# A change to a kernel

A Trainium2 kernel in Tile for eight cores. Each change is traced through the code before it is run; then its result is given, and at the end why.

## The inputs

From the reference program:

~~~python
kernel_name = 'mk_vit_tower_d1_tok_img1024_r4_e381e9'
~~~

The reference program's inputs, by name, type and shape, before any split over the cores:

~~~text
x: bfloat16 [64, 3, 96, 96]
L0_tok_W: bfloat16 [256, 768]
L0_tok_b: bfloat16 [256]
L0_tok_cls_token: bfloat16 [1, 1, 256]
L0_tok_pos_embedding: bfloat16 [1, 37, 256]
L0_attn_Wq: bfloat16 [256, 1024]
L0_attn_bq: bfloat16 [1024]
L0_attn_Wk: bfloat16 [256, 1024]
L0_attn_bk: bfloat16 [1024]
L0_attn_Wv: bfloat16 [256, 1024]
L0_attn_bv: bfloat16 [1024]
L0_attn_Wo: bfloat16 [1024, 256]
L0_attn_bo: bfloat16 [256]
L0_ffn_q_node_w: bfloat16 [15, 256]
L0_ffn_q_node_b: bfloat16 [15]
L0_ffn_q_w1: bfloat16 [16, 256, 64]
L0_ffn_q_b1: bfloat16 [16, 64]
L0_ffn_q_w2: bfloat16 [16, 64, 256]
L0_ffn_q_b2: bfloat16 [16, 256]
L0_ffn_k_node_w: bfloat16 [15, 256]
L0_ffn_k_node_b: bfloat16 [15]
L0_ffn_k_w1: bfloat16 [16, 256, 64]
L0_ffn_k_b1: bfloat16 [16, 64]
L0_ffn_k_w2: bfloat16 [16, 64, 256]
L0_ffn_k_b2: bfloat16 [16, 256]
L0_ffn_v_node_w: bfloat16 [15, 256]
L0_ffn_v_node_b: bfloat16 [15]
L0_ffn_v_w1: bfloat16 [16, 256, 64]
L0_ffn_v_b1: bfloat16 [16, 64]
L0_ffn_v_w2: bfloat16 [16, 64, 256]
L0_ffn_v_b2: bfloat16 [16, 256]
~~~

## The kernel

This version passes the check below.

~~~python
import concourse.bass as bass
import concourse.tile as tile
from concourse import mybir
from concourse.masks import make_identity
from concourse.kernels.custom_comms.mesh import tile_mesh_allgather_device
BF = mybir.dt.bfloat16
F32 = mybir.dt.float32
I32 = mybir.dt.int32
AF = mybir.ActivationFunctionType
OP = mybir.AluOpType
AX = mybir.AxisListType
CORES = ("core_a", "core_b", "hbm")
FFN = ("q", "k", "v")
EPS = 1e-5
MAGIC, K1, K2 = float(0x5F1FFFF9), 2.38924456, 0.703952253
def input_shard_spec():
    return {"x": (CORES, None, None, None)}
def kernel(tc, ins, outs):
    nc = tc.nc
    out = outs[0][:]
    ins = {k: v[:] for k, v in ins.items()}
    vec, act, pe, pool, sp = nc.vector, nc.scalar, nc.tensor, nc.gpsimd, nc.sync
    p = "L0_tok_", "L0_attn_", "L0_ffn_"
    W, Wb, cls, pos = (ins[p[0] + n] for n in ("W", "b", "cls_token", "pos_embedding"))
    A = {n: ins[p[1] + n] for n in ("Wq", "bq", "Wk", "bk", "Wv", "bv", "Wo", "bo")}
    Fi = {f: {n: ins[f"{p[2]}{f}_{n}"] for n in ("node_w", "node_b", "w1", "b1", "w2", "b2")} for f in FFN}
    with tc.sbuf_pool(name="const", bufs=1) as cp, tc.sbuf_pool(name="work", bufs=2) as wp, \
            tc.psum_pool(name="ps", bufs=8) as pp:
        def psum(shape, dt, name):
            return pp.tile(shape, dt, name=name, tag="ps")
        xs = [cp.tile([72, 1536], BF, name=f"xs{h}") for h in range(2)]
        Ws = cp.tile([128, 2, 768], BF, name="Ws")
        rows = cp.tile([18, 128], BF, name="rows")
        posr = cp.tile([39, 256], BF, name="posr")
        zx = cp.tile([128, 512], BF, name="zx")
        ident = cp.tile([128, 128], BF, name="ident")
        vec.memset(zx[:], 0.0)
        dummy = cp.tile([128, 1], F32, name="dummy")
        act.activation(dummy[:], zx[:, 0:1], AF.Exp)
        make_identity(nc, ident[:])
        def xload(h):
            sp.dma_start(out=xs[h][:], in_=ins["x"][4 * h:4 * h + 4].rearrange("b c (hp ph) w -> (b c hp) (ph w)", ph=16))
        xload(0)
        for t in range(2):
            sp.dma_start(out=Ws[:, t], in_=W[128 * t:128 * t + 128, :])
        xload(1)
        act.dma_start(out=posr[0:37, :], in_=pos[0])
        act.dma_start(out=posr[37:38, :], in_=Wb.unsqueeze(0))
        act.dma_start(out=posr[38:39, :], in_=cls[0])
        sel = cp.tile([39, 3, 37], BF, name="sel")
        pool.memset(sel[:], 0.0)
        pool.affine_select(out=sel[:], in_=sel[:], pattern=[[0, 3], [-1, 37]], compare_op=OP.not_equal, fill=1.0, base=0, channel_multiplier=1)
        pool.affine_select(out=sel[:, :, 1:37], in_=sel[:, :, 1:37], pattern=[[0, 3], [0, 36]], compare_op=OP.not_equal, fill=1.0, base=-37, channel_multiplier=1)
        pool.affine_select(out=sel[:, :, 0:1], in_=sel[:, :, 0:1], pattern=[[0, 3], [0, 1]], compare_op=OP.not_equal, fill=1.0, base=-38, channel_multiplier=1)
        ident32 = cp.tile([128, 128], F32, name="ident32")
        pool.tensor_copy(ident32[:], ident[:])
        ones = cp.tile([128, 128], F32, name="ones")
        pool.memset(ones[:], 1.0 / 256.0)
        bc = cp.tile([128, 128], F32, name="bc")
        pool.memset(bc[:], 0.5 * K2 / 32.0)
        gm = cp.tile([128, 4], F32, name="gm")
        pool.memset(gm[:], 0.0)
        for k in range(4):
            pool.memset(gm[32 * k:32 * k + 32, k:k + 1], 1.0)
        H = range(2)
        xT = [cp.tile([128, 3, 8, 37], BF, name=f"xT{f}") for f in H]
        xhi = [cp.tile([128, 2, 8, 37], BF, name=f"xhi{l}") for l in range(2)]
        xlo = [cp.tile([128, 2, 8, 37], BF, name=f"xlo{l}") for l in range(2)]
        k32 = cp.tile([128, 8, 296], F32, name="k32")
        h2 = cp.tile([128, 2, 8, 37], F32, name="h2")
        hidv = [cp.tile([128, 8, 4, 64], BF, name=f"hidv{h}") for h in H]
        q2 = [cp.tile([128, 2, 175], BF, name=f"q2_{h}") for h in H]
        P = [cp.tile([128, 2, 128], BF, name=f"P{h}") for h in H]
        for f in H:
            vec.memset(xT[f][:, :, :, 0:1], 0.0)
        def rowload(q, a, b, src):
            q.dma_start(out=rows[a:b, :], in_=src.rearrange("(t p) -> t p", p=128))
        rowload(sp, 0, 8, A["bq"])
        rowload(sp, 8, 16, A["bk"])
        rowload(sp, 16, 18, A["bo"])
        Wt = {n: cp.tile([128, 2, 1024], BF, name=n) for n in ("Wq", "Wk", "Wv")}
        sp.dma_start(out=Wt["Wv"][:], in_=A["Wv"].rearrange("(c p) n -> p c n", p=128))
        bvb = cp.tile([128, 1024], BF, name="bvb")
        sp.dma_start(out=bvb[:], in_=A["bv"].partition_broadcast(128))
        for n in ("Wq", "Wk"):
            sp.dma_start(out=Wt[n][:], in_=A[n].rearrange("(c p) n -> p c n", p=128))
        nws = cp.tile([45, 256], BF, name="nws")
        nbs = cp.tile([45, 1], BF, name="nbs")
        b1s = cp.tile([128, 3, 8], BF, name="b1s")
        b2x = cp.tile([128, 3, 256], BF, name="b2x")
        M = [cp.tile([128, 3, 4, 64], BF, name=f"M{h}") for h in H]
        dif = cp.tile([128, 15], F32, name="dif")
        mhalf = cp.tile([128, 1], F32, name="mhalf")
        pool.memset(mhalf[:], -0.5)
        Wo = cp.tile([128, 8, 256], BF, name="Wo")
        sp.dma_start(out=Wo[:], in_=A["Wo"].rearrange("(t p) n -> p t n", p=128))
        w1, w2 = {}, {}
        for f in FFN:
            w1[f] = cp.tile([128, 2, 1024], BF, name=f"w1{f}")
            w2[f] = cp.tile([128, 8, 256], BF, name=f"w2{f}")
        def w1load(f):
            for c in range(2):
                sp.dma_start(out=w1[f][:, c, :].rearrange("p (l h) -> p l h", l=16),
                             in_=Fi[f]["w1"][:, c * 128:(c + 1) * 128, :].rearrange("l p h -> p l h"))
        def w2load(f):
            sp.dma_start(out=w2[f][:], in_=Fi[f]["w2"].rearrange("l h o -> (l h) o").rearrange("(p j) o -> p j o", j=8))
        w1load("q")
        WT = cp.tile([128, 6, 256], BF, name="WT")
        rT = cp.tile([128, 18], F32, name="rT")
        hh = cp.tile([128, 2, 8, 37], F32, name="hh")
        def warm(n):
            d = psum([128, 512], F32, "warm")
            for _ in range(n):
                pe.matmul(d[:], lhsT=zx[:, 0:128], rhs=zx[:], start=True, stop=True)
        xp = [[cp.tile([72, 6, 8, 16], BF, name=f"xp{h}{f}", tag=f"xp{h}{f}") for f in H] for h in H]
        def relay(h):
            xv = xs[h][:].rearrange("p (ph w) -> p ph w", w=96)
            for hf in range(2):
                vec.tensor_copy(xp[h][hf][:], xv[:, hf * 8:(hf + 1) * 8, :].rearrange("p a (w b) -> p w a b", w=6))
        def xtrans(h):
            for hf in range(2):
                pt = psum([128, 6, 72], BF, "pt")
                for w in range(6):
                    pe.transpose(pt[:, w, :].rearrange("p (c b q) -> p b c q", c=3, b=4), xp[h][hf][:, w].rearrange("p a b -> p (a b)"), ident[0:72, 0:72])
                dst = xT[hf][:, :, 4 * h:4 * h + 4, 1:37].rearrange("p c b (q w) -> p c b q w", w=6)
                (act.copy if h or hf else vec.tensor_copy)(dst, pt[:].rearrange("p w (c b q) -> p c b q w", c=3, q=6))
        def wtrans(t):
            for k in range(0, 6, 3):
                wps = psum([128, 3, 128], BF, "wps")
                for m in range(3):
                    pe.transpose(wps[:, m, :], Ws[:, t, (k + m) * 128:(k + m + 1) * 128], ident[:])
                (act.copy, vec.tensor_copy)[k // 3](WT[:, k:k + 3, t * 128:(t + 1) * 128], wps[:])
        tiles = [(0, 3), (3, 3), (6, 2)]
        rows_of = [37 * n for _, n in tiles]
        def feat(x, g):
            a, n = tiles[g]
            return x[:, a:a + n, :].rearrange("p i n -> p (i n)")
        def embed(g):
            T = rows_of[g]
            ps = psum([128, 256], F32, "eps")
            for hf in range(2):
                for c in range(3):
                    pe.matmul(ps[0:T], lhsT=feat(xT[hf][:, c], g), rhs=WT[:, 2 * c + hf, :], start=c + hf == 0, stop=False)
            pe.matmul(ps[0:T], lhsT=sel[:].rearrange("p i n -> p (i n)")[:, 0:T], rhs=posr[:], start=False, stop=True)
            return ps
        hs = [wp.tile([128, 256], F32, name=f"hs{g}", bufs=1) for g in range(3)]
        def hsave(g, ps):
            T = rows_of[g]
            act.copy(hs[g][0:T], ps[0:T])
        def ln1(g, ps):
            T = rows_of[g]
            st = wp.tile([128, 6], F32, name="bst")
            mv, v, r = (wp.tile([128, n], F32, name=f"l{n}", tag=f"l{k}") for k, n in enumerate((2, 1, 1)))
            vec.bn_stats(st[0:T], ps[0:T])
            vec.bn_aggr(mv[0:T], st[0:T])
            vec.tensor_scalar(v[0:T], mv[0:T, 1:2], EPS, None, OP.add)
            pool.tensor_tensor(r[0:T], v[0:T], mhalf[0:T], OP.pow)
            return g, ps, mv, r
        def ln1a(g, ps, mv, r):
            T = rows_of[g]
            xh = wp.tile([128, 256], F32, name="xh")
            vec.tensor_scalar(xh[0:T], ps[0:T], mv[0:T, 0:1], r[0:T], OP.subtract, OP.mult)
            return xh
        def trans(g, src, name):
            T = rows_of[g]
            tp = psum([128, 2, 128], F32, name)
            for c in range(2):
                pe.transpose(tp[:, c, 0:T], src[0:T, c * 128:(c + 1) * 128], ident32[0:T, 0:T])
            return tp[:, :, 0:T].rearrange("p c (i n) -> p c i n", n=37)
        def ln1b(g, tv):
            a, n = tiles[g]
            act.copy(xhi[0][:, :, a:a + n, :], tv)
            vec.tensor_tensor(xlo[0][:, :, a:a + n, :], tv, xhi[0][:, :, a:a + n, :], OP.subtract)
        def hcopy(g, tv):
            a, n = tiles[g]
            act.copy(hh[:, :, a:a + n, :], tv)
        def smalls():
            rps = psum([128, 18], BF, "rps")
            pe.transpose(rps[:], rows[:], ident[0:18, 0:18])
            vec.tensor_copy(rT[:], rps[:])
        lnt = {}
        sqs = [cp.tile([128, 2, 4, 37], F32, name=f"sq{h}") for h in H]
        def square(h, t):
            act.activation(sqs[h][:, t], h2[:, t, 4 * h:4 * h + 4], AF.Square)
        def ln2_stats(h):
            src = [h2[:, t, 4 * h:4 * h + 4] for t in range(2)]
            sq = sqs[h]
            st = psum([128, 2, 37], F32, "st")
            for s in range(2):
                for t in range(2):
                    for k in range(4):
                        rhs = sq[:, t, k] if s else src[t][:, k]
                        pe.matmul(st[32 * k:32 * k + 32, s], lhsT=ones[:, 0:32], rhs=rhs, start=t == 0, stop=t == 1, tile_position=(0, 32 * k))
            mb = psum([128, 4, 37], F32, "mb")
            for t in range(2):
                pe.matmul(mb[:], lhsT=ones[:], rhs=src[t], start=t == 0, stop=t == 1)
            m2 = wp.tile([128, 37], F32, name="sm")
            act.activation(m2[:], st[:, 0], AF.Square)
            lnt[h] = src, st, mb, m2
        def ln2_chain(h):
            src, st, mb, m2 = lnt[h]
            v, y, t1 = (wp.tile([128, 37], F32, name=f"s{n}") for n in "vyt")
            yb = wp.tile([128, 4, 37], F32, name="yb")
            R = wp.tile([128, 4, 37], F32, name="R")
            vec.scalar_tensor_tensor(v[:], st[:, 1], EPS, m2[:], OP.add, OP.subtract)
            vec.tensor_scalar(y[:].bitcast(I32), v[:].bitcast(I32), -0.5, MAGIC, OP.mult, OP.add)
            vec.tensor_tensor(t1[:], y[:], y[:], OP.mult)
            vec.tensor_tensor(t1[:], t1[:], v[:], OP.mult)
            vec.scalar_tensor_tensor(y[:], t1[:], K1, y[:], OP.subtract, OP.mult)
            vec.scalar_tensor_tensor(t1[:], y[:], K2 * K2, y[:], OP.mult, OP.mult)
            vec.tensor_tensor(t1[:], t1[:], v[:], OP.mult)
            vec.tensor_tensor(yb[:], y[:].unsqueeze(1).to_broadcast([128, 4, 37]), gm[:].unsqueeze(2).to_broadcast([128, 4, 37]), OP.mult)
            vec.scalar_tensor_tensor(R[:], t1[:].unsqueeze(1).to_broadcast([128, 4, 37]), 3.0, yb[:], OP.subtract, OP.mult)
            return R
        def ln2_center(h):
            src, st, mb, m2 = lnt[h]
            hc = wp.tile([128, 2, 4, 37], F32, name="hc")
            for t in range(2):
                vec.tensor_tensor(hc[:, t], src[t], mb[:], OP.subtract)
            return hc
        def ln2_apply(h, R, hc):
            bps = psum([128, 4, 37], F32, "bps")
            pe.matmul(bps[:], lhsT=bc[:], rhs=R[:], start=True, stop=True)
            d = slice(4 * h, 4 * h + 4)
            for t in range(2):
                vec.tensor_tensor(hc[:, t], hc[:, t], bps[:], OP.mult)
                act.copy(xhi[1][:, t, d], hc[:, t])
            for t in range(2):
                vec.tensor_tensor(xlo[1][:, t, d], hc[:, t], xhi[1][:, t, d], OP.subtract)
        q32 = cp.tile([128, 8, 8, 37], F32, name="q32")
        s32 = [cp.tile([128, 8, 4, 37], F32, name=f"s32_{e}") for e in range(2)]
        def qk():
            for t in range(8):
                for nm in ("Wq", "Wk"):
                    ps = psum([128, 8, 37], F32, "qps")
                    n = 0
                    for c in range(2):
                        for xx in (xhi, xlo):
                            pe.matmul(ps[:], lhsT=Wt[nm][:, c, t * 128:(t + 1) * 128], rhs=xx[0][:, c], start=n == 0, stop=n == 3)
                            n += 1
                    if nm == "Wq":
                        act.activation(q32[:, t], ps[:], AF.Identity, bias=rT[:, t:t + 1])
                    else:
                        vec.tensor_scalar(k32[:, t], ps[:].rearrange("p i n -> p (i n)"), rT[:, 8 + t:9 + t], None, OP.add)
                if t in (3, 5, 7):
                    scores(t - 3)
                if t in (5, 7):
                    attnv(t - 5)
            scores(6)
        def scores(t0):
            ps = [psum([128, 2, 4, 37], F32, f"sps{e}") for e in range(2)]
            for t in range(t0, t0 + 2):
                for pr in range(4):
                    for i in range(2):
                        a = (2 * pr + i) * 37
                        for e in range(2):
                            r = slice(64 * e, 64 * e + 64)
                            pe.matmul(ps[e][64 * i:64 * i + 37, t - t0, pr, :], lhsT=k32[r, t, a:a + 37], rhs=q32[r, t, 2 * pr + i, :], start=True, stop=True)
            for e in range(2):
                act.activation(s32[e][0:37, t0:t0 + 2], ps[e][0:37], AF.Copy, scale=0.125)
                vec.tensor_scalar(s32[e][64:101, t0:t0 + 2], ps[e][64:101], 0.125, None, OP.mult)
        vd = [cp.tile([128, 1024], F32, name=f"vd{g}", tag=f"vd{g}") for g in range(3)]
        v32 = [cp.tile([128, 1024], F32, name=f"v32_{pr}") for pr in range(4)]
        def vproj(g, us=(0, 1)):
            T = rows_of[g]
            for u in us:
                ps = psum([128, 512], F32, "vps")
                n = 0
                for c in range(2):
                    for xx in (xhi, xlo):
                        pe.matmul(ps[0:T], lhsT=feat(xx[0][:, c], g), rhs=Wt["Wv"][:, c, u * 512:(u + 1) * 512], start=n == 0, stop=n == 3)
                        n += 1
                vec.tensor_tensor(vd[g][0:T, u * 512:(u + 1) * 512], ps[0:T], bvb[0:T, u * 512:(u + 1) * 512], OP.add)
        def vmove(g):
            a, n = tiles[g]
            for k in range(n):
                b = a + k
                if k or b % 2:
                    sp.dma_start(out=v32[b // 2][64 * (b % 2):64 * (b % 2) + 37, :], in_=vd[g][37 * k:37 * k + 37, :])
        def values(b):
            for g, (a, n) in enumerate(tiles):
                if a == b and b % 2 == 0:
                    return vd[g][0:37]
            return v32[b // 2][64 * (b % 2):64 * (b % 2) + 37]
        ohi = cp.tile([128, 8, 8, 37], BF, name="ohi")
        olo = cp.tile([128, 8, 8, 37], BF, name="olo")
        def attnv(t0):
            ps = [psum([128, 2, 4, 37], F32, f"ops{i}") for i in range(2)]
            for t in range(t0, t0 + 2):
                for pr in range(4):
                    for i in range(2):
                        for e in range(2):
                            r = slice(64 * i, 64 * i + 37)
                            c0 = (2 * t + e) * 64
                            pe.matmul(ps[i][64 * e:64 * e + 64, t - t0, pr, :], lhsT=values(2 * pr + i)[:, c0:c0 + 64], rhs=s32[e][r, t, pr, :], start=True, stop=True)
            for i in range(2):
                hi, lo = (o[:, t0:t0 + 2].rearrange("p t (pr i) n -> p t pr i n", i=2)[:, :, :, i] for o in (ohi, olo))
                act.copy(hi, ps[i][:])
                vec.tensor_tensor(lo, ps[i][:], hi, OP.subtract)
        wops = {}
        def wo(h, c, ts):
            if ts[0] == 0:
                wops[h, c] = psum([128, 4, 37], F32, "wops")
            ps = wops[h, c]
            for t in ts:
                for o in (ohi, olo):
                    pe.matmul(ps[:], lhsT=Wo[:, t, c * 128:(c + 1) * 128], rhs=o[:, t, 4 * h:4 * h + 4, :], start=t == 0 and o is ohi, stop=t == 7 and o is olo)
            if ts[-1] == 7:
                vec.scalar_tensor_tensor(h2[:, c, 4 * h:4 * h + 4], ps[:], rT[:, 16 + c:17 + c], hh[:, c, 4 * h:4 * h + 4], OP.add, OP.add)
                square(h, c)
        nwT = cp.tile([128, 2, 45], BF, name="nwT")
        nb = cp.tile([45, 1], F32, name="nb")
        b1c = cp.tile([128, 3, 8], F32, name="b1c")
        paths = cp.tile([45, 3, 128], BF, name="paths")
        def node_setup():
            tps = psum([45, 3, 128], BF, "tps")
            for i in range(3):
                pe.transpose(tps[:, i], tt[:, i], ident[:])
            act.copy(paths[:], tps[:])
            nps = psum([128, 2, 46], BF, "nps")
            for c in range(2):
                pe.transpose(nps[:, c, 0:45], nws[:, c * 128:(c + 1) * 128], ident[0:45, 0:45])
            act.copy(nwT[:], nps[:, :, 0:45])
            pool.tensor_scalar(nb[:], nbs[:], -1.0, None, OP.mult)
            pool.tensor_copy(b1c[:], b1s[:])
        def branches(h):
            ps = psum([45, 4, 37], F32, "sp")
            n = 0
            for xx in (xhi, xlo):
                for c in range(2):
                    pe.matmul(ps[:], lhsT=nwT[:, c, :], rhs=xx[1][:, c, 4 * h:4 * h + 4], start=n == 0, stop=n == 3)
                    n += 1
            b = wp.tile([45, 4, 37], BF, name="bits")
            vec.tensor_scalar(b[:], ps[:], nb[:], None, OP.is_ge)
            return b
        def mask(h, i, b):
            ps = psum([128, 4, 37], F32, "mps")
            pe.matmul(ps[:], lhsT=paths[:, i], rhs=b[:], start=True, stop=True)
            vec.tensor_scalar(M[h][:, i, :, 0:37], ps[:], thr[:], None, OP.is_ge)
        k2 = [cp.tile([128, 2, 4, 37], BF, name=f"k2_{h}") for h in H]
        v2 = [cp.tile([128, 256], BF, name=f"v2_{pr}") for pr in range(4)]
        def up(h, i, on_dve=(2, 6), hooks={}):
            f = FFN[i]
            if f == "v":
                hid = hidv[h][:, :, :, 0:37]
            else:
                hid = wp.tile([128, 8, 4, 37], BF, name="hid")[:]
            rl = wp.tile([128, 8, 4, 37], BF, name="rl")
            w1v = w1[f][:].rearrange("p c (q j) -> p c q j", j=8)
            for j in range(8):
                ps = psum([128, 4, 37], F32, "hps")
                for c in range(2):
                    pe.matmul(ps[:], lhsT=w1v[:, c, :, j], rhs=xhi[1][:, c, 4 * h:4 * h + 4], start=c == 0, stop=c == 1)
                if j in on_dve:
                    vec.tensor_scalar(rl[:, j], ps[:], b1c[:, i, j:j + 1], 0.0, OP.add, OP.max)
                else:
                    act.activation(rl[:, j], ps[:], AF.Relu, bias=b1c[:, i, j:j + 1])
                if j in hooks:
                    hooks[j](hid, rl)
            return hid, rl
        def domask(h, i, hr, js=(0, 4)):
            hid, rl = hr
            for j in js:
                m = M[h][:, i, :, 0:37].unsqueeze(1).to_broadcast([128, 4, 4, 37])
                vec.tensor_tensor(hid[:, j:j + 4], rl[:, j:j + 4], m, OP.mult)
        def down(h, i, hr):
            f = FFN[i]
            hid = hr[0]
            for c in range(2):
                ps = psum([128, 4, 37], F32, "ups")
                pe.matmul(ps[:], lhsT=b2x[:, i, c * 128:(c + 1) * 128], rhs=M[h][:, i, :, 0:37], start=True, stop=False)
                for j in range(8):
                    pe.matmul(ps[:], lhsT=w2[f][:, j, c * 128:(c + 1) * 128], rhs=hid[:, j], start=False, stop=j == 7)
                act.copy(q2[h][:, c, 0:148] if f == "q" else k2[h][:, c].rearrange("p i n -> p (i n)"), ps[:].rearrange("p i n -> p (i n)"))
        def downv(h, q, hook=None):
            s2 = slice(2 * q, 2 * q + 2)
            ps = psum([128, 256], F32, "u2ps")
            pe.matmul(ps[:], lhsT=M[h][:, 2, s2, :].rearrange("p i n -> p (i n)"), rhs=b2x[:, 2, :], start=True, stop=False)
            for j in range(8):
                pe.matmul(ps[:], lhsT=hidv[h][:, j, s2, :].rearrange("p i n -> p (i n)"), rhs=w2["v"][:, j, :], start=False, stop=j == 7)
                if j == 4 and hook:
                    hook()
            (act.copy if q == 0 else vec.tensor_copy)(v2[2 * h + q][:], ps[:])
        def softmax(h):
            ps = psum([128, 2, 37], F32, "s2ps")
            for q in range(2):
                for i in range(2):
                    a = (2 * q + i) * 37
                    for c in range(2):
                        pe.matmul(ps[64 * i:64 * i + 64, q, :], lhsT=q2[h][:, c, a:a + 64], rhs=k2[h][:, c, 2 * q + i, :], start=c == 0, stop=c == 1)
            mx = wp.tile([128, 2], F32, name="mx")
            vec.tensor_reduce(mx[:], ps[:], AX.X, OP.max)
            sh = wp.tile([128, 2, 37], F32, name="sh", bufs=1)
            vec.tensor_tensor(sh[:], ps[:], mx[:].unsqueeze(2).to_broadcast([128, 2, 37]), OP.subtract)
            E = es2[h] = wp.tile([128, 2, 37], F32, name="E")
            act.activation(E[:], sh[:], AF.Exp, scale=1.0 / 16.0)
        es2, ris = {}, {}
        def softsum(h):
            ri = ris[h] = wp.tile([128, 2], F32, name="ri")
            vec.tensor_reduce(ri[:], es2[h][:], AX.X, OP.add)
            vec.reciprocal(ri[:], ri[:])
        def softnorm(h):
            for i in range(2):
                r = slice(64 * i, 64 * i + 64)
                vec.tensor_tensor(P[h][r, :, 64 * i:64 * i + 37], es2[h][r], ris[h][r].unsqueeze(2).to_broadcast([64, 2, 37]), OP.mult)
        def ptrans(h):
            PT = wp.tile([128, 2, 2, 37], BF, name="PT")
            tp = psum([128, 2, 2, 64], BF, "ptp")
            for q in range(2):
                pe.transpose(tp[:, q].rearrange("p i n -> p (i n)"), P[h][:, q, :], ident[:])
            vec.tensor_copy(PT[:], tp[:, :, :, 0:37])
            return PT
        ov = out.rearrange("(r hf pr i) n d -> hf pr (i n) r d", r=8, hf=2, pr=2)
        late = [cp.tile([37, 8, 256], BF, name=f"late{i}") for i in range(2)]
        every = {}
        hres = cp.tile([74, 2, 256], F32, name="hres")
        def h2trans():
            tp = psum([74, 2, 256], F32, "tp")
            for q in range(2):
                for c in range(2):
                    pe.transpose(tp[:, q, c * 128:(c + 1) * 128], h2[:, c, 2 * q:2 * q + 2, :].rearrange("p i n -> p (i n)"), ident32[:])
            return tp
        ops = {}
        def residual(h, q):
            op = ops[h, q] = psum([74, 256], F32, "fps")
            a = 4 * h + 2 * q
            for c in range(2):
                pe.matmul(op[:, c * 128:(c + 1) * 128], lhsT=h2[:, c, a:a + 2, :].rearrange("p i n -> p (i n)"), rhs=ident32[:], start=c == 0, stop=False)
        mines = {(h, q): cp.tile([74, 256], BF, name=f"mine{h}{q}") for h in H for q in range(2)}
        def final(h, PT, q):
            op = ops[h, q] if h else psum([74, 256], F32, "fps")
            pe.matmul(op[:], lhsT=PT[:, q].rearrange("p i n -> p (i n)"), rhs=v2[2 * h + q][:], start=not h, stop=True)
            if not h:
                vec.tensor_tensor(mines[h, q][:], op[:], hres[:, q], OP.add)
            else:
                (act.copy, vec.tensor_copy)[q](mines[h, q][:], op[:])
        def last(cc):
            for i in range(2):
                inc = cc.remote_dma_broadcast_einops(late[i][:], mines[1, 1][37 * i:37 * i + 37, :], remote_sem=cc.sems[3 + i], repeat="R P F -> S P R F")
                cc.wait_inc(cc.sems[3 + i], inc, acquire=[late[i][:]])
                sp.dma_start(out=ov[1, 1][37 * i:37 * i + 37], in_=late[i][:])
        def send(cc, h, q):
            inc = cc.remote_dma_broadcast_einops(every[h, q][:], mines[h, q][:], remote_sem=cc.sems[2 * h + q], repeat="R P F -> S P R F")
            cc.wait_inc(cc.sems[2 * h + q], inc, acquire=[every[h, q][:]])
            sp.dma_start(out=ov[h, q], in_=every[h, q][:])
        with tc.manual_schedule(engines={mybir.EngineType.PE, mybir.EngineType.DVE, mybir.EngineType.Activation, mybir.EngineType.Pool, mybir.EngineType.SP}):
            warm(5)
            relay(0)
            xtrans(0)
            wtrans(0)
            wtrans(1)
            relay(1)
            es = [embed(0)]
            ln = [ln1(0, es[0])]
            xtrans(1)
            xh = [ln1a(*ln[0])]
            hsave(0, es[0])
            es.append(embed(1))
            xt = [trans(0, xh[0], "xtp")]
            ln.append(ln1(1, es[1]))
            ln1b(0, xt[0])
            es.append(embed(2))
            xh.append(ln1a(*ln[1]))
            hsave(1, es[1])
            vproj(0, (0,))
            xt.append(trans(1, xh[1], "xtp"))
            ln.append(ln1(2, es[2]))
            ln1b(1, xt[1])
            vproj(0, (1,))
            xh.append(ln1a(*ln[2]))
            hsave(2, es[2])
            w2load("q")
            vmove(0)
            w1load("k")
            xt.append(trans(2, xh[2], "xtp"))
            ln1b(2, xt[2])
            vproj(1)
            vmove(1)
            w2load("k")
            vproj(2)
            vmove(2)
            w1load("v")
            w2load("v")
            for g in range(3):
                hcopy(g, trans(g, hs[g], "htp"))
            smalls()
            pool.memset(b2x[:], 0.0)
            for d in range(4):
                n = 2 ** d
                pool.iota(dif[:, n - 1:2 * n - 1], [[-128, n]], base=0, channel_multiplier=n, allow_small_or_imprecise_dtypes=True)
            ge = [cp.tile([128, 15], F32, name=f"ge{k}") for k in range(3)]
            tt = cp.tile([128, 3, 45], BF, name="tt")
            thr = cp.tile([128, 1], F32, name="thr")
            pool.memset(tt[:], 0.0)
            for k, lim in enumerate((0.0, 64.0, 128.0)):
                pool.tensor_scalar(ge[k][:], dif[:], lim, None, OP.is_ge)
            pool.tensor_tensor(ge[0][:], ge[0][:], ge[2][:], OP.add)
            pool.tensor_scalar(ge[1][:], ge[1][:], 2.0, None, OP.mult)
            for i in range(3):
                pool.tensor_tensor(tt[:, i, 15 * i:15 * i + 15], ge[1][:], ge[0][:], OP.subtract)
            pool.tensor_scalar(ge[2][:], tt[:, 0, 0:15], 0.0, None, OP.max)
            for h in H:
                pool.memset(q2[h][:, :, 148:175], 0.0)
                pool.memset(P[h][:], 0.0)
                pool.memset(M[h][:], 0.0)
                for j in range(8):
                    pool.memset(hidv[h][:, j, :, 37:64], 0.0)
            vec.tensor_reduce(thr[:], ge[2][:], AX.X, OP.add)
            for i, f in enumerate(FFN):
                sp.dma_start(out=nws[15 * i:15 * i + 15, :], in_=Fi[f]["node_w"])
                sp.dma_start(out=nbs[15 * i:15 * i + 15, :], in_=Fi[f]["node_b"].unsqueeze(1))
                sp.dma_start(out=b1s[:, i, :], in_=Fi[f]["b1"].rearrange("l h -> (l h)").rearrange("(p j) -> p j", j=8))
                sp.dma_start(out=b2x[0:128:8, i, :], in_=Fi[f]["b2"])
        with tc.manual_schedule(engines={mybir.EngineType.PE, mybir.EngineType.DVE, mybir.EngineType.Activation}):
            qk()
            three = (0, 0), (0, 1), (1, 0)
            for hc in three:
                wo(*hc, (0, 1))
            attnv(4)
            for hc in three:
                wo(*hc, (2, 3))
            attnv(6)
            for hc in three:
                wo(*hc, (4, 5))
            node_setup()
            for hc in three:
                wo(*hc, (6, 7))
            wo(1, 1, range(4))
            ln2_stats(0)
            RA = [ln2_chain(0)]
            wo(1, 1, range(4, 8))
            RA.append(ln2_center(0))
            tp = h2trans()
            ln2_apply(0, *RA)
            ln2_stats(1)
            act.copy(hres[:], tp[:])
        bA = branches(0)
        hq = up(0, 0, ())
        for i in range(3):
            mask(0, i, bA)
        RB = ln2_chain(1), ln2_center(1)
        domask(0, 0, hq)
        hk = up(0, 1, (4,))
        down(0, 0, hq)
        domask(0, 1, hk)
        hv = up(0, 2)
        ln2_apply(1, *RB)
        down(0, 1, hk)
        domask(0, 2, hv)
        bB = branches(1)
        hq = up(1, 0)
        softmax(0)
        for i in range(3):
            mask(1, i, bB)
        softsum(0)
        domask(1, 0, hq)
        softnorm(0)
        for k, key in enumerate(((0, 0), (0, 1), (1, 0))):
            every[key] = cp.tile([74, 8, 256], BF, name=f"every{k}", tag=f"vd{k}")
        with tc.collective(replica_groups=[list(range(8))], shared_outs=[e[:] for e in (*every.values(), *late)], sems=5) as cc, \
                tc.manual_schedule(engines={mybir.EngineType.PE, mybir.EngineType.DVE, mybir.EngineType.Activation}):
            hk = up(1, 1)
            downv(0, 0)
            domask(1, 1, hk)
            downv(0, 1)
            PT = ptrans(0)
            down(1, 0, hq)
            for q in range(2):
                final(0, PT, q)
                send(cc, 0, q)
            down(1, 1, hk)
            def upper(hid, rl):
                softnorm(1)
                domask(1, 2, (hid, rl), (0,))
            hv = up(1, 2, (2, 5), {1: lambda hid, rl: softmax(1), 4: lambda hid, rl: softsum(1), 6: upper})
            domask(1, 2, hv, (4,))
            residual(1, 0)
            residual(1, 1)
            downv(1, 0)
            PT = ptrans(1)
            def early():
                final(1, PT, 0)
                send(cc, 1, 0)
            for c in range(2):
                d = slice(128 * c, 128 * c + 128)
                ps = psum([128, 128], F32, "u3ps")
                pe.matmul(ps[:], lhsT=M[1][:, 2, 2:4, :].rearrange("p i n -> p (i n)"), rhs=b2x[:, 2, d], start=True, stop=False)
                for j in range(8):
                    pe.matmul(ps[:], lhsT=hidv[1][:, j, 2:4, :].rearrange("p i n -> p (i n)"), rhs=w2["v"][:, j, d], start=False, stop=j == 7)
                (act.copy, vec.tensor_copy)[c](v2[3][:, d], ps[:])
                if c == 0:
                    early()
            op = ops[1, 1]
            for c in range(2):
                d = slice(128 * c, 128 * c + 128)
                pe.matmul(op[:, d], lhsT=PT[:, 1].rearrange("p i n -> p (i n)"), rhs=v2[3][:, d], start=False, stop=c == 1)
            vec.tensor_copy(mines[1, 1][:], op[:])
            last(cc)
~~~

## The check

Each version is built for the chip and then run in the instruction-level simulator with its race detector on. The run must end, and the outputs must be finite and agree with the reference within bounds. A version can fail by a data race, a semaphore race, a deadlock, NaN or inf, wrong values, a read of memory that it has not written, or a refusal by the build. The simulator fills memory that was never written with NaN and refuses most reads of bytes that still belong to an earlier tile. Tile gives a tile its slot at its first write; tiles of one tag take their slots in the order in which the code first writes them, while other ready work may be reordered; a deadlock over slots is found when the kernel is built.

## Change 1, to the kernel above

~~~diff
--- before.py
+++ after.py
@@ -255,10 +255,10 @@
                         a = (2 * pr + i) * 37
                         for e in range(2):
                             r = slice(64 * e, 64 * e + 64)
-                            pe.matmul(ps[e][64 * i:64 * i + 37, t - t0, pr, :], lhsT=k32[r, t, a:a + 37], rhs=q32[r, t, 2 * pr + i, :], start=True, stop=True)
-            for e in range(2):
-                act.activation(s32[e][0:37, t0:t0 + 2], ps[e][0:37], AF.Copy, scale=0.125)
-                vec.tensor_scalar(s32[e][64:101, t0:t0 + 2], ps[e][64:101], 0.125, None, OP.mult)
+                            m = (64, 37)[i]
+                            pe.matmul(ps[e][64 * i:64 * i + m, t - t0, pr, :], lhsT=k32[r, t, a:a + m], rhs=q32[r, t, 2 * pr + i, :], start=True, stop=True)
+            act.activation(s32[0][0:101, t0:t0 + 2], ps[0][0:101], AF.Copy, scale=0.125)
+            vec.tensor_scalar(s32[1][0:101, t0:t0 + 2], ps[1][0:101], 0.125, None, OP.mult)
         vd = [cp.tile([128, 1024], F32, name=f"vd{g}", tag=f"vd{g}") for g in range(3)]
         v32 = [cp.tile([128, 1024], F32, name=f"v32_{pr}") for pr in range(4)]
         def vproj(g, us=(0, 1)):
@@ -462,19 +462,20 @@
             es.append(embed(2))
             xh.append(ln1a(*ln[1]))
             hsave(1, es[1])
+            ln.append(ln1(2, es[2]))
             vproj(0, (0,))
             xt.append(trans(1, xh[1], "xtp"))
-            ln.append(ln1(2, es[2]))
             ln1b(1, xt[1])
+            xh.append(ln1a(*ln[2]))
             vproj(0, (1,))
-            xh.append(ln1a(*ln[2]))
             hsave(2, es[2])
             w2load("q")
             vmove(0)
             w1load("k")
+            vproj(1, (0,))
             xt.append(trans(2, xh[2], "xtp"))
             ln1b(2, xt[2])
-            vproj(1)
+            vproj(1, (1,))
             vmove(1)
             w2load("k")
             vproj(2)
@@ -525,10 +526,9 @@
             node_setup()
             for hc in three:
                 wo(*hc, (6, 7))
-            wo(1, 1, range(4))
             ln2_stats(0)
             RA = [ln2_chain(0)]
-            wo(1, 1, range(4, 8))
+            wo(1, 1, range(8))
             RA.append(ln2_center(0))
             tp = h2trans()
             ln2_apply(0, *RA)
~~~

### Trace

1. The diff, in order.
   - `scores`: the matmul gets `m = (64, 37)[i]`, so image 0 of each pair writes PSUM rows 0:64 from 64 columns of `k32`. The four evacuations per call become two: ACT takes `ps[0][0:101]` into `s32[0]`, and DVE takes `ps[1][0:101]` into `s32[1]`.
   - Front part: `ln1(2, es[2])` moves ahead of `vproj(0, (0,))`, and `ln1a(*ln[2])` ahead of `vproj(0, (1,))`. `vproj(1)` is split around `trans(2)`. Tags touched are `bst`, `l0`–`l2`, `xh`, PSUM `ps`, and the buffers `vd[1]`, `xhi[0]`, `xlo[0]`.
   - Tail: `wo(1, 1, range(4))` and `range(4, 8)` merge into one `range(8)` after `ln2_chain(0)`.

2. Does the wider slice of `k32` stay inside a row? `a = (2 * pr + i) * 37`. For i=0, pr=0 gives 0:64, pr=1 gives 74:138 and pr=3 gives 222:286. For i=1, pr=3 gives 259:296. The row `[128, 8, 296]` ends at 296, so all are inside it. The extra 27 columns are the first 27 columns of image 2pr+1. The single `vec.tensor_scalar(k32[:, t], ...)` writes all 296 columns of each t, so they are written and finite. `scores(0)` is called at t=3, after t=0 and 1 are complete; `scores(6)` follows the loop. No unwritten read arises here.

3. Are all rows of `ps[e][0:101]` written before the wide read? For each of two t and four pr, i=0 writes rows 0–63 and i=1 writes rows 64–100, on 37 columns. Together that is 0–100 over 2·4·37 = 296 columns, or 1184 bytes, inside one 2 KiB bank. No gap at rows 37–63 remains, which would have existed with M=37; the line `m = (64, 37)[i]` fills it.

4. Could the wider output upset accumulation bits? The Trainium skill states that a starting matmul clears bits over the bank times the quadrants it writes, rounded up to 32 partitions. M=37 already covered quadrants 0 and 1, and M=64 covers the same two. Every matmul here has `start=True, stop=True`, so no open partial sum in the bank can be cleared. Data from other columns stays, since only bits are cleared.

5. Tile positions: contraction rows start at 0 or 64, outputs at 0 or 64, each 64 wide, so the array position is legal. The two row tiles e=0 and e=1 write `ps[0]` and `ps[1]`, which are different PSUM tiles and so different banks. Row tiles therefore do not share a bank. ACT now reads only bank `ps[0]` and DVE only `ps[1]`, so the two readers no longer meet on one bank.

6. Who reads the new SBUF rows? `s32[e][0:101, t0:t0+2]` now holds surplus scores in rows 37–63. `attnv` uses `r = slice(64 * i, 64 * i + 37)`, that is 0:37 and 64:101, so the surplus is never contracted. The wanted rows keep the factor 0.125 on both engines. Rows 64:101 of `s32[0]` change writer from DVE to ACT, and rows 0:37 of `s32[1]` from ACT to DVE; the waits are generated from the tile accesses, so `attnv` waits on the new writers. `scores(2)` writes t 2–3, while `attnv(0)` reads t 0–1. ACT and DVE may both read PSUM and write SBUF, and start partition 0 with 101 rows is legal.

7. `ln1(2)` earlier: is its input ready, and are slots free? `es.append(embed(2))` stands before it, and `embed(2)` on PE needs only `xT`, `WT`, `sel` and `posr`, nothing DVE does later. Tags `l0`, `l1`, `l2` have two slots; the third `mv`, `v`, `r` need those of g=0. Their last reader is `ln1a(*ln[0])`, earlier on DVE. `bst` of g=0 was last read by `bn_aggr`, also earlier. The Pool power op keeps its place in Pool order and `mhalf` is set long before. So no cycle appears in these tags.

8. `ln1a(2)` earlier: it takes the third `xh`, whose slot belongs to `xh[0]`. The reader of `xh[0]` is `trans(0, xh[0], "xtp")` on PE, issued before `embed(2)`. It does not depend on anything DVE does after `ln1a(2)`. DVE order is now bn of g=2, add of vproj(0,0), subtract of ln1b(1), `ln1a(2)`, add of vproj(0,1). PE order is embed(2), vproj(0,0), trans(1), vproj(0,1). Each DVE entry needs a PE entry already ahead. List indices hold: `ln[2]` is appended before it is used, and `xh[2]` is appended third.

9. `vproj(1, (0,))` before `trans(2)`: does it read halves of `xhi[0]` not yet there? `feat(..., 1)` covers images 3–5, written by `ln1b(1, xt[1])` above. `ln1b(2)` writes images 6–7, a disjoint range. The DVE add of vproj(1,0) precedes ln1b(2)'s subtract, and its PE matmuls precede `trans(2)`, so the orders agree. `vmove(1)` still follows both halves of `vd[1]`, since `vproj(1, (1,))` sits above it.

10. PSUM slots for that stretch: count allocations from warm=1, pt 2–3, wps 4–7, eps0=8, pt 9–10, eps1=11, xtp0=12, eps2=13, vps 14, xtp1=15, vps 16, vps(1,0)=17, xtp2=18, vps(1,1)=19, then 20 and 21. Even with strict rotation, 21 would need 13. The readers of eps2 are `ln1(2)`, `ln1a(2)` and `hsave(2)`, all written earlier. Number 17 needs eps1's old slot neighbour, 9, read by xtrans(1)'s copy. Nothing waits on itself.

11. `wo(1, 1, range(8))`: `ts[0] == 0` allocates, `ts[-1] == 7` finishes, start falls at t=0 with `ohi` and stop at t=7 with `olo`. The sixteen matmuls are the same sum in the same order. `ln2_stats(0)` now comes before that allocation; it reads h2 of images 0–3, written by `wo(0, 0)` and `wo(0, 1)`, and `sqs[0]`. None of these needs wo(1,1).

12. On DVE `ln2_chain(0)` stays before wo(1,1)'s add; on ACT `m2` stays before `square(1, 1)`. `ln2_stats(1)` still follows `square(1, 1)`. Live PSUM is st, mb, wops, then tp and bps, at most about seven with the next st and mb. That is within 8 slots even so. The three other `wops` end at `(6, 7)`, earlier.

13. Weighing: no fault was found. The riskiest new access is the 101-row read of `ps[e]`, whose rows 37–63 would be unwritten without `m = (64, 37)[i]`; that line closes it, and `slice(64 * i, 64 * i + 37)` keeps the surplus out of the result. The reordering moves work only behind its producers. The forecast is that the check passes.

Verdict before the run: it passes the check (chance of passing: 93 in 100).

### Result

The version passed the check.

## Why change 1 passed

A near version read memory that it had not written, or went out of bounds:

~~~text
concourse.bass_interp.WorkerFailure: Worker process crashed during simulation: 1 (exit code 1), 2 (exit code 1), 3 (exit code 1), 4 (exit code 1), 5 (exit code 1), 6 (exit code 1), 7 (exit code 1), 8 (exit code 1)
Worker 1 raised RuntimeError: Attempt to read data for psum tensor sps0_540 (id: 34) accessed memory that's potentially conflicting with
- qps_492 (line 30, id: 26)
(The other workers' errors are in this exception's `raised`, and on stderr.)
~~~

From that version to this one:

~~~diff
--- before.py
+++ after.py
@@ -256,5 +256,6 @@
                         for e in range(2):
                             r = slice(64 * e, 64 * e + 64)
-                            pe.matmul(ps[e][64 * i:64 * i + 37, t - t0, pr, :], lhsT=k32[r, t, a:a + 37], rhs=q32[r, t, 2 * pr + i, :], start=True, stop=True)
+                            m = (64, 37)[i]
+                            pe.matmul(ps[e][64 * i:64 * i + m, t - t0, pr, :], lhsT=k32[r, t, a:a + m], rhs=q32[r, t, 2 * pr + i, :], start=True, stop=True)
             act.activation(s32[0][0:101, t0:t0 + 2], ps[0][0:101], AF.Copy, scale=0.125)
             vec.tensor_scalar(s32[1][0:101, t0:t0 + 2], ps[1][0:101], 0.125, None, OP.mult)
~~~

It could most easily have broken in `scores`. Both evacuations now read one block, `ps[0][0:101]` and `ps[1][0:101]`, where the earlier kernel read rows 0:37 and 64:101 separately and never touched rows 37–63.

The line `m = (64, 37)[i]` closes that gap. Image 0 of each pair writes rows 0–63 and image 1 writes rows 64–100, over all 2·4·37 = 296 columns. The wider `lhsT` slice reaches at most `a + m` = 222 + 64 = 286 of 296 columns, all written by the `k32` evacuation. The surplus scores in rows 37–63 are never contracted, because `attnv` reads only `slice(64 * i, 64 * i + 37)`.

The near version differs only in these matmul lines. With 37 rows for both images, rows 37–63 of the bank kept what the slot's earlier tile had left. The message names that pair: `sps0_540` was read while memory "potentially conflicting with" `qps_492` lay under it. The `qps` tile is `[128, 8, 37]`, so it covers those rows.

The deciding rule, most reads of bytes still belonging to an earlier tile are refused, comes from the message and the stated check. What the near version would give on a chip is not run.

The trace in hindsight. Step 3 decided it, naming "rows 37–63" and the line that fills them; step 6 added that `attnv` skips the surplus.

Step 5 is false in "each 64 wide": with `m = (64, 37)[i]` the output at row 64 has 37 rows.

Step 7 is false in "Their last reader is `ln1a(*ln[0])`" for all three: `v` is last read by the Pool power op in `ln1`; `mv` and `r` are read by `ln1a`. That op comes earlier still, so the slot argument survives.

Step 10 is false in "eps1's old slot neighbour, 9": by its own count number 9, a `pt` tile of `xtrans(1)`, stands next to eps0 (8), not eps1 (11). The reader it names is right, so the argument survives.

The pass settles the doubts about slot order in the moved front part and the merged `wo(1, 1, range(8))`.

To carry over. When separate PSUM evacuations are merged into one wider read, check that the matmuls write every row between the old ranges, that the widened operand stays inside written data, and that later readers skip the filler.
